# A change to a kernel

A Trainium2 kernel in raw Bass for eight cores. Each change is traced through the code before it is run; then its result is given, and at the end why.

## The inputs

From the reference program:

~~~python
kernel_name = 'mk_prb_d1_jaxref_r4_2d4126'
~~~

The reference program's inputs, by name, type and shape, before any split over the cores:

~~~text
L0_attn_x: float32 [8, 512, 256]
L0_attn_W_q: float32 [256, 256]
L0_attn_b_q: float32 [256]
L0_attn_W_k: float32 [256, 256]
L0_attn_b_k: float32 [256]
L0_attn_W_v: float32 [256, 256]
L0_attn_b_v: float32 [256]
L0_attn_W_o: float32 [256, 256]
L0_attn_b_o: float32 [256]
L0_attn_rel_k_table: float32 [5, 16]
L0_attn_rel_v_table: float32 [5, 16]
L0_ffn_W_r: float32 [256, 256]
L0_ffn_W_k: float32 [256, 256]
L0_ffn_W_v: float32 [256, 256]
L0_ffn_mu_r: float32 [256]
L0_ffn_mu_k: float32 [256]
~~~

## The kernel

This version passes the check below. Parts that the changes do not touch are left out, as marked.

~~~python
from contextlib import ExitStack
import numpy as np
import concourse.bass as bass
from concourse import mybir
F32 = mybir.dt.float32
F16 = mybir.dt.float16
ALU = mybir.AluOpType
AX = mybir.AxisListType
ACT = mybir.ActivationFunctionType
CORES = 8
P = 128
SEQ, E = 512, 256
HEADS, HD = 16, 16
CH = E // P
TB = SEQ // P
GROUP = 4
NG = HEADS // GROUP
PAIRS = HEADS // 2
SCALE = 0.25
M_UNIT = 64.0
TWO_UNITS = float(np.full(2, M_UNIT, np.float16).view(np.float32)[0])
MASKED = -1e30
EPS = 1e-5
M_ROW = 3 * HD
APART = 64
KEY_AT = [768, 0, 512, 384]
HEAD_COLS = 1280
STACK_ROWS = 64
SETS = [(pair, 1) for pair in range(PAIRS)]
SET_OF = list(range(PAIRS))
EARLY_SETS = 2
SHIFT = 112
(B_Q, B_K, B_V, REL_0, REL_1, REL_2, MU_R, MU_K, REL_V0) = range(0, 18, 2)
COLS = 18
WARM_UP = 12
STEPS = 64
LAST = 128
FILLS = [[(0, 0)], [(3, 384), (1, 0)], [(2, 0)]]
PV_ORDER = [0, 1, 3, 2]
POOL_ORDER = [
# ... lines 41 to 50 left out
SP_ORDER = [
# ... lines 52 to 57 left out
PE_AT = {
# ... lines 59 to 76 left out
ACT_AT = {
# ... lines 78 to 92 left out
DVE_AT = {
# ... lines 94 to 101 left out
def mixer_block(nc, x, w_qk_in, w_rest_in, cols_in_dram, rows_in_dram, out):
    with ExitStack() as ctx:
        def sb(name, shape, dt=F32):
            return ctx.enter_context(nc.sbuf_tensor(name, shape, dt))
        def sem(name):
            return ctx.enter_context(nc.semaphore(name))
        x_nat = sb("x_nat", [P, TB, E])
        w_qk = sb("w_qk", [P, 2, CH, E])
        w_rest = sb("w_rest", [P, 5, CH, E])
        cols = sb("cols", [P, COLS])
        rows = sb("rows", [P, E + 3 * HD])
        w_v, w_o = w_rest[:, 0], w_rest[:, 4]
        b_o_all = rows[:, 0:E]
        rel_v_all = rows[:, E:].rearrange("p (r d) -> p r d", d=HD)
        zeros = sb("zeros", [P, SEQ], F16)
        ident = sb("ident", [P, P])
# ... lines 118 to 126 left out
        v_bias = sb("v_bias", [P, CH])
        rel_v_own, rel_v_prev = sb("rel_v_own", [P, HD]), sb("rel_v_prev", [P, HD])
        stats, mean_var = sb("stats", [P, TB, 6]), sb("mean_var", [P, TB, 2])
        root, rstd = sb("root", [P, TB]), sb("rstd", [P, TB])
        xn = sb("xn", [P, TB, E])
        xf = sb("xf", [P, CH, SEQ + 1])
        qh, ql, kh, kl = (sb(n, [P, CH, SEQ], F16) for n in ("qh", "ql", "kh", "kl"))
        q_pair = sb("q_pair", [P, 4, SEQ], F16)
        q_stack = sb("q_stack", [P, PAIRS, SEQ], F16)
        k_stack = sb("k_stack", [P, PAIRS, SEQ], F16)
        split_q = [nc.dram_tensor(f"split_q{c}", (2 * P, SEQ), F16, kind="Internal").ap() for c in range(CH)]
        split_k = [nc.dram_tensor(f"split_k{c}", (2 * P, SEQ), F16, kind="Internal").ap() for c in range(CH)]
# ... lines 139 to 145 left out
        band_sum = [sb(f"band_sum{g}", [P, GROUP, TB]) for g in range(NG)]
        band_a, band_b = sb("band_a", [P, TB, GROUP, HD]), sb("band_b", [P, TB, GROUP, HD])
        band_v = [sb(f"band_v{g}", [P, TB, GROUP, HD]) for g in range(NG)]
        v0 = sb("v0", [P, TB, HEADS, 2 * HD])
        v_own, v_next, v_prev = (sb(n, [P, TB, E]) for n in ("v_own", "v_next", "v_prev"))
        oT = [sb(f"oT{g}", [P, SEQ]) for g in range(NG)]
        denom, inv = ([sb(f"{n}{g}", [P, TB, GROUP]) for g in range(NG)] for n in ("denom", "inv"))
        num = [sb(f"num{g}", [P, TB, GROUP, HD]) for g in range(NG)]
        y = xn
        yT = sb("yT", [P, CH, SEQ])
        dx, xr, xk = (sb(n, [P, CH, SEQ]) for n in ("dx", "xr", "xk"))
        ffn_act = sb("ffn_act", [P, CH, SEQ])
        gate = dx[:, :, :].rearrange("p c n -> p (c n)").rearrange("p (t n) -> p t n", n=E)
        w_sum = sb("w_sum", [P, TB, E])
        result = w_sum
        probs = [sb(f"probs{i}", [P, GROUP, HEAD_COLS]) for i in (1, 0)][::-1]
        qf, kf = sb("qf", [P, CH, SEQ]), sb("kf", [P, CH, SEQ])
        k_own, k_prev = sb("k_own", [P, CH, SEQ]), sb("k_prev", [P, CH, SEQ])
        band_prod = sb("band_prod", [P, CH, 2, SEQ])
        def psum(name, *shape):
            return ctx.enter_context(nc.psum_tensor(name, [P, *shape], F32))
        bank = [psum(f"bank{i}", SEQ) for i in range(3)]
        fill_banks = psum("fill_banks", 3, SEQ)
        bank += [fill_banks[:, i, :] for i in range(3)] + [psum(f"bank{i}", SEQ) for i in (6, 7)]
        max_bank, fill_bank, o_bank, turn = bank[0:3], bank[3:6], bank[6], bank[7]
        xn_bank = {(0, 0): bank[6], (1, 0): bank[7], (0, 1): bank[5], (1, 1): bank[1]}
        proj_bank = {(0, 0): bank[4], (1, 0): bank[5], (0, 1): bank[6], (1, 1): bank[7]}
        ffn_k_bank, gate_bank, ffn_v_bank, attn_bank, y_bank = (
            (o_bank, o_bank), (o_bank, o_bank), (turn, turn), (bank[1], bank[2]), (bank[3], turn))
        x_in = [sem(f"x_in{j}") for j in range(2)]
        w_in = [sem(f"w_{n}_in") for n in ("k", "q", "v", "ffn_o")]
        stack_ends, ones_ready = sem("stack_ends"), sem("ones_ready")
        cols_in, rows_in = sem("cols_in"), sem("rows_in")
        warm_ready, ident_ready, consts_ready, cols_ready, rows_ready = (
            sem(n) for n in ("warm_ready", "ident_ready", "consts_ready", "cols_ready", "rows_ready"))
        stats_made, aggr_made, roots_made, rstd_made, xn_made, xn_turned = (
            sem(n) for n in ("stats_made", "aggr_made", "roots_made", "rstd_made", "xn_made", "xn_turned"))
        xf_act, xf_dve = sem("xf_act"), sem("xf_dve")
        proj_made = [sem("k_made"), sem("q_made")]
        kh_made, kf_made, qf_made, qh_made, q_masked, q_masked_act = (
            sem(n) for n in ("kh_made", "kf_made", "qf_made", "qh_made", "q_masked", "q_masked_act"))
        k_near_made = sem("k_near_made")
        low_made, split_stored, stack_loaded = [sem("k_low_made"), sem("q_low_made")], [], []
        for c in range(CH):
            split_stored.append([sem(f"stored_{n}{c}") for n in ("kh", "qh", "kl", "ql")])
            stack_loaded.append(sem(f"stack_loaded{c}"))
        prod_made, pairs_summed, band_taken, beside_made = (
            sem(n) for n in ("prod_made", "pairs_summed", "band_taken", "beside_made"))
        max_scored = [sem("first_max_scored"), sem("second_max_scored")]
        max_taken, m_rounded, m_turned, m_copied, band_shifted, band_exped = (
# ... lines 196 to 204 left out
            sem(n) for n in ("band_step", "band_values", "heads_turned", "heads_taken", "denom_made", "inv_made",
                             "y_made"))
        y_turned, yT_stored, yT_end_stored, attn_made, summed = (
            sem(n) for n in ("y_turned", "yT_stored", "yT_end_stored", "attn_made", "summed"))
        dx_made, xk_made, xr_made, ffn_k_made, relu_made, squared, gate_made, tanh_made = (
            sem(n) for n in ("dx_made", "xk_made", "xr_made", "ffn_k_made", "relu_made", "squared", "gate_made",
                             "tanh_made"))
        ffn_v_made, ffn_taken, residual_made, ffn_added = (
            sem(n) for n in ("ffn_v_made", "ffn_taken", "residual_made", "ffn_added"))
        out_stored = sem("out_stored")
        def heads_of(s):
            first, n = SETS[s]
            return 2 * first, 2 * (first + n)
        def in_chunk(s):
            lo, hi = heads_of(s)
            return lo // 8, slice(lo % 8, lo % 8 + hi - lo)
        block = ctx.enter_context(nc.Block())
        @block.sync
        def _(sp):
            x_rows = x.rearrange("(t p) e -> p t e", p=P)
            for j in range(2):
                sp.dma_start(x_nat[:, 2 * j:2 * j + 2, :], x_rows[:, 2 * j:2 * j + 2, :]).then_inc(x_in[j], 16)
            for n in (1, 0):
                sp.dma_start(w_qk[:, n], w_qk_in[:, n]).then_inc(w_in[n], 16)
            sp.dma_start(cols[:, :], cols_in_dram).then_inc(cols_in, 16)
            sp.dma_start(rows[:, :], rows_in_dram).then_inc(rows_in, 16)
            sp.wait_ge(x_in[0], 16)
            sp.wait_ge(x_in[1], 16)
            sp.dma_start(w_rest[:, 0:1], w_rest_in[:, 0:1]).then_inc(w_in[2], 16)
            sp.wait_ge(w_in[0], 16)
            sp.wait_ge(w_in[1], 16)
            sp.dma_start(w_rest[:, 1:5], w_rest_in[:, 1:5]).then_inc(w_in[3], 16)
            def store(c, n):
                src, dst, ready, value = ((kh, split_k, kh_made, c + 1), (qh, split_q, qh_made, c + 1),
                                          (kl, split_k, low_made[0], c + 1), (ql, split_q, low_made[1], c + 1))[n]
                half = n // 2
                sp.wait_ge(ready, value)
                sp.dma_start(dst[c][P * half:P * (half + 1), :], src[:, c, :]).then_inc(split_stored[c][n], 16)
            def load(c, part, b):
                stored, stack, src, slab, halves = (((0,), k_stack, split_k, 0, 1), ((1,), q_stack, split_q, 2, 1),
                                                    ((0, 2), k_stack, split_k, 1, 2), ((1, 3), q_stack, split_q, 0, 2))[part]
                sp.wait_ge(stack_ends, 2)
                for n in stored:
                    sp.wait_ge(split_stored[c][n], 16)
                rows = src[c].rearrange("(l b e i) t -> b l e (i t)", l=2, b=2, i=4)
                at = APART * b + HD * slab
                sp.dma_start(stack[at:at + HD * halves, 4 * c:4 * c + 4, :].rearrange("p i t -> p (i t)"),
                             rows[b, 0:halves]).then_inc(stack_loaded[c], 16)
            def store_m(s):
                sp.wait_ge(m_copied, s + 1)
                sp.dma_start(q_stack[M_ROW::APART, s, :].rearrange("b (t q) -> b t q", q=P),
                             mT[s][:, :]).then_inc(m_row[s], 16)
            def shift(n):
                if n == 0:
                    sp.wait_ge(v_sides_made, 2)
                    sp.wait_ge(consts_ready, 5)
                dst, src = ((v_prev[1:SHIFT + 1, :, :], v_next[0:SHIFT, :, :]), (v_prev[SHIFT + 1:P, :, :], v_next[SHIFT:P - 1, :, :]),
                            (v_prev[0:1, 1:TB, :], v_next[P - 1:P, 0:TB - 1, :]))[n]
                sp.dma_start(dst, src).then_inc(v_shifted, 16)
            jobs = dict(store=store, load=load, m=store_m, shift=shift)
            for job, *args in SP_ORDER:
                jobs[job](*args)
            out_rows = out.rearrange("(t p) e -> p t e", p=P)
            for j in range(2):
                sp.wait_ge(summed, j + 1)
                sp.dma_start(out_rows[:, 2 * j:2 * j + 2, :], result[:, 2 * j:2 * j + 2, :]).then_inc(out_stored, 16)
            sp.wait_ge(out_stored, 32)
        @block.gpsimd
        def _(pool):
            nc.gpsimd.memset(zeros[:, :].bitcast(F32), 0.0).then_inc(warm_ready, 1)
            nc.gpsimd.memset(eps_col[:, :], EPS).then_inc(warm_ready, 1)
            nc.gpsimd.memset(ident[:, :], 0.0).then_inc(ident_ready, 1)
            nc.gpsimd.memset(xf[:, :, 0:1], 0.0).then_inc(warm_ready, 1)
            pool.wait_ge(ident_ready, 1)
            nc.gpsimd.affine_select(out=ident[:, :], in_=ident[:, :], compare_op=ALU.not_equal, fill=1.0, base=0,
                                    pattern=[[-1, P]], channel_multiplier=1).then_inc(ident_ready, 1)
            for stack, value in ((q_stack, 0.0), (k_stack, TWO_UNITS)):
                nc.gpsimd.memset(stack[:, :, :].rearrange("p h t -> p (h t)").bitcast(F32), value).then_inc(stack_ends, 1)
            nc.gpsimd.memset(key_mask[:, :], 0.0).then_inc(consts_ready, 1)
            pool.wait_ge(consts_ready, 1)
            nc.gpsimd.affine_select(out=key_mask[:, :], in_=key_mask[:, :], compare_op=ALU.is_ge, fill=MASKED,
                                    base=SEQ - P - 2, pattern=[[-1, SEQ]], channel_multiplier=1).then_inc(consts_ready, 1)
            pool.wait_ge(cols_in, 16)
            for dst, b, rel in ((k_bias, B_K, REL_0), (k_own_bias, B_K, REL_2), (k_prev_bias, B_K, REL_1), (v_bias, B_V, REL_V0)):
                nc.gpsimd.tensor_tensor(dst[:, :], cols[:, b:b + CH], cols[:, rel:rel + CH], ALU.add).then_inc(cols_ready, 1)
            for dst, a in ((rest_r, MU_R), (rest_k, MU_K)):
                nc.gpsimd.tensor_scalar(dst[:, :], cols[:, a:a + CH], -1.0, 1.0, ALU.mult,
                                        ALU.add).then_inc(cols_ready, 1)
            nc.gpsimd.memset(band_prod[:, :, 1, 0:1], MASKED / HD).then_inc(consts_ready, 1)
            nc.gpsimd.memset(v0[:, :, :, HD:2 * HD], 1.0).then_inc(consts_ready, 1)
            nc.gpsimd.tensor_copy(ident16[:, :], ident[:, :]).then_inc(ident_ready, 1)
            pool.wait_ge(ident_ready, 3)
# ... lines 297 to 300 left out
            pool.wait_ge(rows_in, 16)
            for dst, r in ((rel_v_own, 2), (rel_v_prev, 1)):
                nc.gpsimd.tensor_tensor(dst[:, :], rel_v_all[:, r, :], rel_v_all[:, 0, :],
                                        ALU.subtract).then_inc(rows_ready, 1)
            pool.wait_ge(cols_ready, 6)
            pool.wait_ge(rows_ready, 2)
            def low_half(c, n):
                whole, high, low, made, high_made = ((kf, kh, kl, kf_made, kh_made), (qf, qh, ql, qf_made, qh_made))[n]
                pool.wait_ge(made, c + 1)
                pool.wait_ge(high_made, c + 1)
                nc.gpsimd.tensor_tensor(low[:, c, :], whole[:, c, :], high[:, c, :], ALU.subtract).then_inc(low_made[n], 1)
            def band_product(c, a):
                pool.wait_ge(k_near_made, 2 * c + 1 + a)
                pool.wait_ge(qf_made, c + 1)
                if a == 0:
                    made = nc.gpsimd.tensor_tensor(band_prod[:, c, 0, :], k_own[:, c, :], qf[:, c, :], ALU.mult)
                else:
                    made = nc.gpsimd.tensor_tensor(band_prod[:, c, 1, 1:SEQ], k_prev[:, c, 0:SEQ - 1], qf[:, c, 1:SEQ], ALU.mult)
                made.then_inc(prod_made, 1)
            def value_sides(n):
                dst, rel = ((v_next, rel_v_prev), (v_own, rel_v_own))[n]
                wide = [P, TB * HEADS, HD]
                pool.wait_ge(v_taken, 2)
                nc.gpsimd.tensor_tensor(dst[:, :, :].rearrange("p t (h d) -> p (t h) d", d=HD),
                                        v0[:, :, :, 0:HD].rearrange("p t h d -> p (t h) d"),
                                        rel[:, :].unsqueeze(1).to_broadcast(wide), ALU.add).then_inc(v_sides_made, 2)
            def mask(pair, j):
                pool.wait_ge(probs_made, 5 * pair + (2, 4, 5, 4)[j])
                width = P if j == TB - 1 else P + 1
                part = probs[pair // 2 % 2][:, 2 * (pair % 2):2 * (pair % 2) + 2, KEY_AT[j]:KEY_AT[j] + width]
                nc.gpsimd.affine_select(out=part, in_=part, compare_op=ALU.is_ge, fill=0.0, base=-2,
                                        pattern=[[0, 2], [1, width]], channel_multiplier=-1).then_inc(probs_masked, 1)
            def near_values(g, step):
                hs = slice(GROUP * g, GROUP * (g + 1))
                own_e, prev_e = band_exp[:, 0, hs, :], band_exp[:, 1, hs, :]
                cs = slice(GROUP * g * HD, GROUP * (g + 1) * HD)
                own = v_own[:, :, cs].rearrange("p t (h d) -> p t h d", d=HD)
                prev = v_prev[:, :, cs].rearrange("p t (h d) -> p t h d", d=HD)
                wide = [P, TB, GROUP, HD]
                if step == 0:
                    pool.wait_ge(band_exped, 2 * g + 2)
                    nc.gpsimd.tensor_tensor(band_sum[g][:, :, :], own_e, prev_e, ALU.add).then_inc(band_step, 1)
                elif step == 1:
                    pool.wait_ge(v_sides_made, 4)
                    if g > 0:
                        pool.wait_ge(band_values, g)
                    nc.gpsimd.tensor_tensor(band_a[:, :, :, :], own, own_e.rearrange("p h t -> p t h").unsqueeze(3).to_broadcast(wide),
                                            ALU.mult).then_inc(band_step, 1)
                elif step == 2:
                    pool.wait_ge(v_shifted, 48)
                    nc.gpsimd.tensor_tensor(band_b[:, :, :, :], prev, prev_e.rearrange("p h t -> p t h").unsqueeze(3).to_broadcast(wide),
                                            ALU.mult).then_inc(band_step, 1)
                else:
                    pool.wait_ge(band_step, 3 * g + 3)
                    nc.gpsimd.tensor_tensor(band_v[g][:, :, :, :], band_a[:, :, :, :], band_b[:, :, :, :],
                                            ALU.add).then_inc(band_values, 1)
            def residual(j):
                w = slice(2 * j, 2 * j + 2)
                nc.gpsimd.tensor_tensor(w_sum[:, w, :], x_nat[:, w, :], b_o_all.unsqueeze(1).to_broadcast([P, 2, E]),
                                        ALU.add).then_inc(residual_made, 1)
            def add_ffn(j):
                w = slice(2 * j, 2 * j + 2)
                pool.wait_ge(ffn_taken, j + 1)
                pool.wait_ge(residual_made, j + 1)
                nc.gpsimd.tensor_tensor(w_sum[:, w, :], w_sum[:, w, :], gate[:, w, :], ALU.add).then_inc(ffn_added, 1)
            jobs = dict(low=low_half, prod=band_product, sides=value_sides, mask=mask, near=near_values, residual=residual,
                        add_ffn=add_ffn)
            for job, *args in POOL_ORDER:
                jobs[job](*args)
        @block.scalar
        def _(act):
            act.wait_ge(warm_ready, 3)
            nc.scalar.activation(table_of_sqrt[:, :], eps_col[:, :], ACT.Sqrt)
            for j in range(2):
                act.wait_ge(aggr_made, j + 1)
                nc.scalar.activation(root[:, 2 * j:2 * j + 2], mean_var[:, 2 * j:2 * j + 2, 1], ACT.Sqrt,
                                     bias=eps_col[:, 0:1]).then_inc(roots_made, 1)
            nc.scalar.activation(table_of_exp[:, :], eps_col[:, :], ACT.Exp)
            for j in range(2):
                act.wait_ge(xn_turned, j + 1)
                at = 1 + 2 * P * j
                nc.scalar.activation(xf[:, 0, at:at + 2 * P], xn_bank[0, j][:, 0:2 * P], ACT.Copy).then_inc(xf_act, 1)
            def take_k(c):
                act.wait_ge(proj_made[0], c + 1)
                act.wait_ge(cols_ready, 6)
                for dst, made in ((kh, kh_made), (kf, kf_made)):
                    nc.scalar.activation(dst[:, c, :], proj_bank[0, c][:, :], ACT.Identity,
                                         bias=k_bias[:, c:c + 1]).then_inc(made, 1)
            def take_k_near(c):
                for dst, bias in ((k_own, k_own_bias), (k_prev, k_prev_bias)):
                    nc.scalar.activation(dst[:, c, :], proj_bank[0, c][:, :], ACT.Identity,
                                         bias=bias[:, c:c + 1]).then_inc(k_near_made, 1)
            def take_q(c):
                act.wait_ge(proj_made[1], c + 1)
                act.wait_ge(cols_in, 16)
                for dst, made in ((qh, qh_made), (qf, qf_made)):
                    nc.scalar.activation(dst[:, c, :], proj_bank[1, c][:, :], ACT.Identity,
                                         bias=cols[:, B_Q + c:B_Q + c + 1]).then_inc(made, 1)
            def take_band(c):
                act.wait_ge(pairs_summed, c + 1)
                nc.scalar.activation(band[c][:, :, :, :].rearrange("p t a h -> p (t a h)"), turn[:, 0:2 * 8 * TB],
                                     ACT.Copy).then_inc(band_taken, 1)
            def mask_pair(i):
                nc.scalar.activation(q_pair[:, i, :], qh[:, 0, :], ACT.Copy, scale=pair_ones[:, i:i + 1]).then_inc(q_masked_act, 1)
            def take_v(j):
                act.wait_ge(v_made, j + 1)
                nc.scalar.activation(v0[:, 2 * j:2 * j + 2, :, 0:HD], fill_bank[j][:, :].rearrange("p (t h d) -> p t h d", t=2, d=HD),
                                     ACT.Copy).then_inc(v_taken, 1)
            def take_m(s):
                lo, hi = heads_of(s)
                act.wait_ge(m_turned, s + 1)
                nc.scalar.activation(mT[s][:, :], turn[0:(hi - lo) * TB, 0:P // 2].bitcast(F16), ACT.Copy).then_inc(m_copied, 1)
                if s < EARLY_SETS:
                    act.wait_ge(m_copied, s + 1)
                    nc.scalar.dma_start(q_stack[M_ROW::APART, s, :].rearrange("b (t q) -> b t q", q=P),
                                        mT[s][:, :]).then_inc(m_row[s], 16)
            def exp_band(s):
                lo, hi = heads_of(s)
                act.wait_ge(band_shifted, s + 1)
                nc.scalar.activation(band_exp[:, :, lo:hi, :], band_arg[:, :, lo:hi, :], ACT.Exp,
                                     scale=SCALE).then_inc(band_exped, 1)
            def take_oT(g):
                act.wait_ge(o_added, g + 1)
                nc.scalar.activation(oT[g][:, :], o_bank[:, :], ACT.Copy).then_inc(o_taken, 1)
            def take_yT(c):
                act.wait_ge(y_turned, 2 + c)
                tokens = slice(0, SEQ // (1 + c))
                nc.scalar.activation(yT[:, c, tokens], y_bank[1 - c][:, tokens], ACT.Identity, bias=v_bias[:, c:c + 1]).then_inc(yT_stored, 1)
            def relu(c):
                act.wait_ge(ffn_k_made, c + 1)
                nc.scalar.activation(ffn_act[:, c, :], ffn_k_bank[c][:, :], ACT.Relu, scale=0.5).then_inc(relu_made, 1)
            def tanh(j):
                act.wait_ge(gate_made, j + 1)
                nc.scalar.activation(gate[:, 2 * j:2 * j + 2, :].rearrange("p t n -> p (t n)"), gate_bank[j][:, :],
                                     ACT.Tanh, scale=0.5).then_inc(tanh_made, 1)
            def exp_fill(pair, f):
                g, first = pair // 2, 2 * (pair % 2)
                if f == 0 and pair % 2 == 0 and g >= 2:
                    act.wait_ge(o_added, g - 1)
                if f == 4:
# ... lines 441 to 444 left out
                else:
                    b, j = f % 2, f // 2
                    act.wait_ge(scored[b], 3 * pair + 1 + j)
                    dst, src = probs[g % 2][:, first + b, KEY_AT[j]:KEY_AT[j] + SEQ], fill_bank[f % 3][:, :]
                nc.scalar.activation(dst, src, ACT.Exp, scale=SCALE).then_inc(probs_made, 1)
            jobs = dict(take_k=take_k, take_k_near=take_k_near, take_q=take_q, band=take_band, mask_pair=mask_pair, v=take_v, m_row=take_m,
                        band_exp=exp_band, exp=exp_fill, oT=take_oT, yT=take_yT, relu=relu, tanh=tanh)
# ... lines 452 to 461 left out
        def _(dve):
# ... lines 463 to 466 left out
            for j in range(2):
                dve.wait_ge(x_in[j], 16)
                for t in (2 * j, 2 * j + 1):
                    last = nc.vector.bn_stats(stats[:, t, :], x_nat[:, t, :])
                last.then_inc(stats_made, 1)
                dve.wait_ge(stats_made, j + 1)
                for t in (2 * j, 2 * j + 1):
                    last = nc.vector.bn_aggr(mean_var[:, t, :], stats[:, t, :])
                last.then_inc(aggr_made, 1)
            for j in range(2):
                dve.wait_ge(roots_made, j + 1)
# ... lines 478 to 483 left out
            for j in range(2):
                dve.wait_ge(xn_turned, j + 1)
                at = 1 + 2 * P * j
                nc.vector.tensor_copy(xf[:, 1, at:at + 2 * P], xn_bank[1, j][:, 0:2 * P]).then_inc(xf_dve, 1)
            def mix(c, dst, rest, made):
                dve.wait_ge(dx_made, c + 1)
                nc.vector.scalar_tensor_tensor(dst[:, c, :], dx[:, c, :], rest[:, c:c + 1], xf[:, c, 1:SEQ + 1], ALU.mult,
                                               ALU.add).then_inc(made, 1)
            dve.wait_ge(xf_act, 2)
            dve.wait_ge(xf_dve, 2)
            for c in range(CH):
                nc.vector.tensor_tensor(dx[:, c, :], xf[:, c, 0:SEQ], xf[:, c, 1:SEQ + 1], ALU.subtract).then_inc(dx_made, 1)
            dve.wait_ge(cols_ready, 6)
            for c in range(CH):
# ... lines 498 to 503 left out
            def near_max(c, step):
                if step == 0:
                    dve.wait_ge(band_taken, c + 1)
                    made = nc.vector.tensor_tensor(beside[c][:, :, :], band[c][:, :, 0, :], band[c][:, :, 1, :], ALU.max)
                else:
                    dve.wait_ge(beside_made, 2 * c + 1)
                    made = nc.vector.tensor_scalar(beside[c][:, :, :], beside[c][:, :, :], -1.0 / M_UNIT, None, ALU.mult)
                made.then_inc(beside_made, 1)
            def settle(s):
                c, eight = in_chunk(s)
                first, n = SETS[s]
                dve.wait_ge(max_taken, 8 * (first + n))
                dve.wait_ge(beside_made, 2 * c + 2)
                nc.vector.scalar_tensor_tensor(m16[s][:, :, :], mx[s][:, :, :], -1.0 / M_UNIT,
                                               beside[c][:, :, eight].rearrange("p t h -> p h t"),
                                               ALU.mult, ALU.min).then_inc(m_rounded, 1)
            def shift_band(s):
                c, eight = in_chunk(s)
                lo, hi = heads_of(s)
                dve.wait_ge(m_rounded, s + 1)
                for a in range(2):
                    last = nc.vector.scalar_tensor_tensor(band_arg[:, a, lo:hi, :], m16[s][:, :, :], M_UNIT,
                                                          band[c][:, :, a, eight].rearrange("p t h -> p h t"),
                                                          ALU.mult, ALU.add)
                last.then_inc(band_shifted, 1)
            def take_heads(g):
                src = turn[:, :].rearrange("p (t h d) -> p t h d", t=TB, h=GROUP)
                dve.wait_ge(heads_turned, g + 1)
                dve.wait_ge(band_values, g + 1)
                nc.vector.tensor_tensor(denom[g][:, :, :], src[:, :, :, HD], band_sum[g][:, :, :].rearrange("p h t -> p t h"),
                                        ALU.add).then_inc(denom_made, 1)
                nc.vector.tensor_tensor(num[g][:, :, :, :], src[:, :, :, 0:HD], band_v[g][:, :, :, :],
                                        ALU.add).then_inc(heads_taken, 1)
            def invert(g):
                dve.wait_ge(denom_made, g + 1)
                nc.vector.reciprocal(inv[g][:, :, :], denom[g][:, :, :]).then_inc(inv_made, 1)
            def normalise(g):
                dve.wait_ge(inv_made, g + 1)
                dve.wait_ge(heads_taken, g + 1)
                nc.vector.tensor_tensor(y[:, :, GROUP * g * HD:GROUP * (g + 1) * HD].rearrange("p t (h d) -> p t h d", d=HD),
                                        num[g][:, :, :, :], inv[g][:, :, :].unsqueeze(3).to_broadcast([P, TB, GROUP, HD]),
                                        ALU.mult).then_inc(y_made, 1)
            def take_yT_end():
                dve.wait_ge(y_turned, 4)
                tokens = slice(SEQ // 2, SEQ)
                nc.vector.tensor_scalar(yT[:, 1, tokens], turn[:, tokens], v_bias[:, 1:2], None, ALU.add).then_inc(yT_end_stored, 1)
            def square(c):
                dve.wait_ge(relu_made, c + 1)
                nc.vector.scalar_tensor_tensor(ffn_act[:, c, :], ffn_k_bank[c][:, :], 0.0, ffn_act[:, c, :], ALU.max,
                                               ALU.mult).then_inc(squared, 1)
            def take_ffn(j):
                dve.wait_ge(ffn_v_made, j + 1)
                dve.wait_ge(tanh_made, j + 1)
                half = gate[:, 2 * j:2 * j + 2, :].rearrange("p t n -> p (t n)")
                nc.vector.scalar_tensor_tensor(half, half, 1.0, ffn_v_bank[j][:, :], ALU.add, ALU.mult).then_inc(ffn_taken, 1)
            def take_out(j):
                dve.wait_ge(attn_made, j + 1)
                dve.wait_ge(ffn_added, j + 1)
                w = slice(2 * j, 2 * j + 2)
                nc.vector.tensor_tensor(result[:, w, :].rearrange("p t n -> p (t n)"), attn_bank[j][:, :],
                                        w_sum[:, w, :].rearrange("p t n -> p (t n)"), ALU.add).then_inc(summed, 1)
            jobs = dict(beside=near_max, settle=settle, shift=shift_band, denom=take_heads, invert=invert,
                        normalise=normalise, yT_end=take_yT_end, square=square, ffn=take_ffn, out=take_out)
            for n in range(LAST):
                if n < STEPS:
                    pair, b, qb = n // 8, n % 2, TB - 1 - n % 8 // 2
                    s = SET_OF[pair]
                    width = P * (qb + 1)
                    dve.wait_ge(max_scored[b], n // 2 + 1)
                    nc.vector.tensor_tensor_reduce(out=max_bank[n % 3][:, 0:width], in0=max_bank[n % 3][:, 0:width],
                                                   in1=key_mask[:, SEQ - width:SEQ], scale=1.0, scalar=MASKED,
                                                   op0=ALU.add, op1=ALU.max,
                                                   accum_out=mx[s][:, 2 * (pair - SETS[s][0]) + b, qb:qb + 1]).then_inc(max_taken, 1)
                for job, *args in DVE_AT.get(n, ()):
                    jobs[job](*args)
        @block.tensor
        def _(pe):
            pe.wait_ge(warm_ready, 1)
            for _ in range(WARM_UP):
                nc.tensor.matmul(max_bank[0][:, :], zeros[:, 0:P], zeros[:, :], start=True, stop=True)
            pe.wait_ge(ident_ready, 2)
            for t in range(TB):
                pe.wait_ge(xn_made, t + 1)
                for c in range(CH):
                    last = nc.tensor.transpose(xn_bank[c, t // 2][:, P * (t % 2):P * (t % 2 + 1)], xn[:, t, P * c:P * (c + 1)], ident[:, :])
                if t % 2 == 1:
                    last.then_inc(xn_turned, 1)
            pe.wait_ge(warm_ready, 3)
            pe.wait_ge(xf_act, 2)
            pe.wait_ge(xf_dve, 2)
            def project(n, c, ci):
                if ci == 0 and c == 0:
                    pe.wait_ge(w_in[n], 16)
                last = nc.tensor.matmul(proj_bank[n, c][:, :], w_qk[:, n, ci, P * c:P * (c + 1)], xf[:, ci, 1:SEQ + 1],
                                        start=(ci == 0), stop=(ci == CH - 1))
                if ci == CH - 1:
                    last.then_inc(proj_made[n], 1)
            def values(i):
                t, ci = i // CH, i % CH
                if i == 0:
                    pe.wait_ge(w_in[2], 16)
                    pe.wait_ge(k_near_made, 2)
                    pe.wait_ge(qf_made, 1)
                last = nc.tensor.matmul(fill_bank[t // 2][:, E * (t % 2):E * (t % 2 + 1)], xf[:, ci, 1 + P * t:1 + P * (t + 1)],
                                        w_v[:, ci, :], start=(ci == 0), stop=(ci == CH - 1))
                if i % 4 == 3:
                    last.then_inc(v_made, 1)
            def sum_pairs(c, t):
                if t == 0:
                    pe.wait_ge(prod_made, 2 * c + 2)
                    pe.wait_ge(consts_ready, 3)
                    pe.wait_ge(ones_ready, 2)
                    pe.wait_ge(*TURN_FREE["pairs", c])
                for a in range(2):
                    at = 8 * (2 * t + a)
                    last = nc.tensor.matmul(turn[:, at:at + 8], band_prod[:, c, a, P * t:P * (t + 1)], head_ones[:, 0:8],
                                            start=True, stop=True)
                if t == TB - 1:
                    last.then_inc(pairs_summed, 1)
            TURN_FREE = {
                ("pairs", 0): (qf_made, 2), ("m", 0): (band_taken, 1), ("m", 1): (m_copied, 1), ("pairs", 1): (m_copied, 2),
# ... lines 625 to 629 left out
            def turn_m(s):
                n = SETS[s][1]
                pe.wait_ge(m_rounded, s + 1)
                pe.wait_ge(*TURN_FREE["m", s])
                if s == 0:
                    pe.wait_ge(ident_ready, 3)
                nc.tensor.transpose(turn[0:2 * n * TB, 0:P // 2].bitcast(F16), m16[s][:, :, :].rearrange("p h t -> p (h t)"),
                                    ident16[:, :]).then_inc(m_turned, 1)
            def turn_heads(g):
                pe.wait_ge(o_taken, g + 1)
                pe.wait_ge(*TURN_FREE["heads", g])
                for t in range(TB):
                    last = nc.tensor.transpose(turn[:, P * t:P * (t + 1)], oT[g][:, P * t:P * (t + 1)], ident[:, :])
                last.then_inc(heads_turned, 1)
            def turn_y(c, j):
                pe.wait_ge(y_made, 2 * c + 2)
                if c == 1 and j == 0:
                    pe.wait_ge(probs_made, 5 * PAIRS - 1)
                else:
                    pe.wait_ge(*TURN_FREE["y", c])
                for t in (2 * j, 2 * j + 1):
                    last = nc.tensor.transpose((y_bank[0] if c == 1 and j == 0 else turn)[:, P * t:P * (t + 1)],
                                               y[:, t, P * c:P * (c + 1)], ident[:, :])
                last.then_inc(y_turned, 1)
            def ffn_keys(c, ci):
                if ci == 0:
                    pe.wait_ge(*((k_near_made, 4) if c == 0 else (squared, 1)))
                    pe.wait_ge(xk_made, CH)
                    pe.wait_ge(w_in[3], 16)
                last = nc.tensor.matmul(ffn_k_bank[c][:, :], w_rest[:, 1, ci, P * c:P * (c + 1)], xk[:, ci, :],
                                        start=(ci == 0), stop=(ci == CH - 1))
                if ci == CH - 1:
                    last.then_inc(ffn_k_made, 1)
            def gates(i):
                t, ci = i // CH, i % CH
                if i == 0:
                    pe.wait_ge(xr_made, CH)
                    pe.wait_ge(squared, 2)
                if i == 4:
                    pe.wait_ge(tanh_made, 1)
                last = nc.tensor.matmul(gate_bank[t // 2][:, E * (t % 2):E * (t % 2 + 1)],
                                        xr[:, ci, P * t:P * (t + 1)], w_rest[:, 2, ci, :], start=(ci == 0), stop=(ci == CH - 1))
                if i % 4 == 3:
                    last.then_inc(gate_made, 1)
            def ffn_values(i):
                t, ci = i // CH, i % CH
                if i == 0:
                    pe.wait_ge(squared, 2)
                if i % 4 == 0:
                    pe.wait_ge(*TURN_FREE["ffn_v", i // 4])
                last = nc.tensor.matmul(ffn_v_bank[t // 2][:, E * (t % 2):E * (t % 2 + 1)],
                                        ffn_act[:, ci, P * t:P * (t + 1)], w_rest[:, 3, ci, :], start=(ci == 0), stop=(ci == CH - 1))
                if i % 4 == 3:
                    last.then_inc(ffn_v_made, 1)
            def project_out(i):
                ci, j = i // 2, i % 2
                if ci == 0 and j == 0:
                    pe.wait_ge(max_taken, STEPS)
                if j == 0:
                    pe.wait_ge(yT_stored, ci + 1)
                elif ci == 1:
                    pe.wait_ge(yT_end_stored, 1)
                for t in (2 * j, 2 * j + 1):
                    last = nc.tensor.matmul(attn_bank[j][:, E * (t % 2):E * (t % 2 + 1)], yT[:, ci, P * t:P * (t + 1)],
                                            w_o[:, ci, :], start=(ci == 0 and t % 2 == 0), stop=(ci == CH - 1),
                                            skip_group_check=True)
                if ci == CH - 1:
                    last.then_inc(attn_made, 1)
            def max_scores(n):
                pair, b, qb = n // 8, n % 2, TB - 1 - n % 8 // 2
                qs, ks = slice(P * qb, P * (qb + 1)), slice(0, P * (qb + 1))
                if n == 0:
                    pe.wait_ge(kh_made, 1)
                if n == STEPS // 2:
                    pe.wait_ge(stack_loaded[1], 16 * 8)
                if n < STEPS // 2 and n % 8 == 0:
                    pe.wait_ge(*((q_masked, 1) if pair == 0 else (q_masked_act, pair)))
                if n >= 3:
                    pe.wait_ge(max_taken, n - 2)
                if pair < 4:
                    rows = slice(APART * b, APART * (b + 1))
                    query, keys = q_pair[rows, pair, qs], kh[rows, 0, ks]
                else:
                    rows = slice(APART * b, APART * b + M_ROW)
                    query, keys = q_stack[rows, pair, qs], k_stack[rows, pair, ks]
                nc.tensor.matmul(max_bank[n % 3][:, ks], query, keys, start=True, stop=True).then_inc(max_scored[b], 1)
            def fill(pair, f):
                if f == 0:
                    pe.wait_ge(stack_loaded[pair // 4], 16 * 8)
                    pe.wait_ge(m_row[pair], 16)
                    if pair == 0:
# ... lines 721 to 723 left out
                for j, col in FILLS[f]:
                    for b in range(2):
                        rows = slice(APART * b, APART * b + STACK_ROWS)
                        last = nc.tensor.matmul(fill_bank[(2 * f + b) % 3][:, col:col + SEQ - P * j],
                                                k_stack[rows, pair, P * j:P * (j + 1)], q_stack[rows, pair, P * j:SEQ],
                                                start=True, stop=True)
                        if (j, col) == FILLS[f][-1]:
                            last.then_inc(scored[b], 1)
            def weigh_values(g, j):
                pe.wait_ge(probs_masked, 8 * g + 5 + PV_ORDER.index(j))
                if j == PV_ORDER[0]:
                    if g == 0:
                        pe.wait_ge(tanh_made, 2)
                        pe.wait_ge(consts_ready, 4)
                    else:
                        pe.wait_ge(o_taken, g)
                for i in range(GROUP):
                    last = nc.tensor.matmul(o_bank[32 * i:32 * (i + 1), P * j:SEQ], v0[:, j, GROUP * g + i, :],
                                            probs[g % 2][:, i, KEY_AT[j]:KEY_AT[j] + SEQ - P * j], start=(j == PV_ORDER[0]),
                                            stop=(j == PV_ORDER[-1]), skip_group_check=True)
                if j == PV_ORDER[-1]:
                    last.then_inc(o_added, 1)
            jobs = dict(proj=project, v=values, pairs=sum_pairs, m=turn_m, heads=turn_heads, yT=turn_y,
                        fill=fill, pv=weigh_values, ffn_k=ffn_keys, gate=gates, ffn_v=ffn_values, o=project_out)
            for n, c, ci in ((1, 0, 0), (1, 0, 1), (0, 0, 0), (0, 0, 1)):
                project(n, c, ci)
            for n in range(LAST):
                if n < STEPS:
                    max_scores(n)
                for job, *args in PE_AT.get(n, ()):
                    jobs[job](*args)
def kernel(L0_attn_x, L0_attn_W_q, L0_attn_b_q, L0_attn_W_k, L0_attn_b_k, L0_attn_W_v, L0_attn_b_v, L0_attn_W_o,
           L0_attn_b_o, L0_attn_rel_k_table, L0_attn_rel_v_table, L0_ffn_W_r, L0_ffn_W_k, L0_ffn_W_v, L0_ffn_mu_r,
           L0_ffn_mu_k):
    import concourse.bacc as bacc
    from concourse.bass_utils import run_bass_kernel_spmd
    def by_channel(w):
        return np.asarray(w).reshape(CH, P, E).transpose(1, 0, 2)
    def column(v):
        return np.asarray(v).reshape(CH, P).T
    apart = np.arange(E).reshape(CH, PAIRS // CH, 2, HD).transpose(0, 2, 3, 1).reshape(-1)
    w_qk = np.stack([by_channel(np.asarray(L0_attn_W_k)[:, apart]), by_channel(np.asarray(L0_attn_W_q)[:, apart])], axis=1)
    w_rest = np.stack([by_channel(L0_attn_W_v), by_channel(np.asarray(L0_ffn_W_k).T), by_channel(np.asarray(L0_ffn_W_r).T),
                       by_channel(np.asarray(L0_ffn_W_v).T), by_channel(L0_attn_W_o)], axis=1)
    rel_k = [np.tile(np.asarray(L0_attn_rel_k_table)[r], HEADS)[apart] for r in range(3)]
    cols = np.concatenate([column(v) for v in (np.asarray(L0_attn_b_q)[apart], np.asarray(L0_attn_b_k)[apart], L0_attn_b_v, *rel_k, L0_ffn_mu_r, L0_ffn_mu_k,
                                              np.tile(np.asarray(L0_attn_rel_v_table)[0], HEADS))], axis=1)
    row = np.concatenate([np.asarray(L0_attn_b_o), np.asarray(L0_attn_rel_v_table)[0:3].reshape(-1)])
    rows = np.broadcast_to(row, (P, row.size))
    shared = {n: np.ascontiguousarray(a) for n, a in (("w_qk_dram", w_qk), ("w_rest_dram", w_rest), ("cols_dram", cols), ("rows_dram", rows))}
    x = np.asarray(L0_attn_x)
    nc = bacc.Bacc("TRN2", target_bir_lowering=False, num_devices=CORES, dynamic_dma_scratch_size=4096)
    args = [nc.dram_tensor("x_dram", (SEQ, E), F32, kind="ExternalInput").ap()]
    args += [nc.dram_tensor(n, a.shape, F32, kind="ExternalInput").ap() for n, a in shared.items()]
    args.append(nc.dram_tensor("out_dram", (SEQ, E), F32, kind="ExternalOutput").ap())
    mixer_block(nc, *args)
    run = run_bass_kernel_spmd(nc, [{"x_dram": np.ascontiguousarray(x[b]), **shared} for b in range(CORES)],
                               core_ids=list(range(CORES)))
    return np.stack([run.results[b]["out_dram"] for b in range(CORES)])
~~~

## The check

Each version is built for the chip and then run in the instruction-level simulator with its race detector on. The run must end, and the outputs must be finite and agree with the reference within bounds. A version can fail by a data race, a semaphore race, a deadlock, NaN or inf, wrong values, a read of memory that it has not written, or a refusal by the build. The simulator fills memory that was never written with NaN and refuses most reads of bytes that still belong to an earlier tile. The race detector takes semaphore waits and drains, with what follows from them, as order. Queue order serves between TensorE's matmuls and transposes, except in the row-tile case below; on another engine it does not order a compute instruction's write after an earlier compute instruction's read, whatever the distance. It also counts as data races, when nothing orders them, two engines on one PSUM bank and 32-partition quadrant, reads included; two matmuls from different row tiles of one tiling mode into one bank and quadrant; and two Pool instructions in which different Q7 cores both read or both write the same 16 partitions, the cores being counted from each operand's start partition. A wait on an engine's compute instruction covers its earlier compute instructions. Most reads of SBUF or PSUM bytes last written under another tensor's name are refused, padding included.

## Change 1, to the kernel above

~~~diff
--- before.py
+++ after.py
@@ -168,7 +168,7 @@
         fill_banks = psum("fill_banks", 3, SEQ)
         bank += [fill_banks[:, i, :] for i in range(3)] + [psum(f"bank{i}", SEQ) for i in (6, 7)]
         max_bank, fill_bank, o_bank, turn = bank[0:3], bank[3:6], bank[6], bank[7]
-        xn_bank = {(0, 0): bank[6], (1, 0): bank[7], (0, 1): bank[5], (1, 1): bank[1]}
+        xn_bank = {(0, 0): bank[6], (1, 0): bank[7], (0, 1): bank[3], (1, 1): bank[1]}
         proj_bank = {(0, 0): bank[4], (1, 0): bank[5], (0, 1): bank[6], (1, 1): bank[7]}
         ffn_k_bank, gate_bank, ffn_v_bank, attn_bank, y_bank = (
             (o_bank, o_bank), (o_bank, o_bank), (turn, turn), (bank[1], bank[2]), (bank[3], turn))
@@ -226,7 +226,6 @@
                 sp.dma_start(x_nat[:, 2 * j:2 * j + 2, :], x_rows[:, 2 * j:2 * j + 2, :]).then_inc(x_in[j], 16)
             for n in (1, 0):
                 sp.dma_start(w_qk[:, n], w_qk_in[:, n]).then_inc(w_in[n], 16)
-            sp.dma_start(cols[:, :], cols_in_dram).then_inc(cols_in, 16)
             sp.dma_start(rows[:, :], rows_in_dram).then_inc(rows_in, 16)
             sp.wait_ge(x_in[0], 16)
             sp.wait_ge(x_in[1], 16)
@@ -239,17 +238,19 @@
                                           (kl, split_k, low_made[0], c + 1), (ql, split_q, low_made[1], c + 1))[n]
                 half = n // 2
                 sp.wait_ge(ready, value)
-                sp.dma_start(dst[c][P * half:P * (half + 1), :], src[:, c, :]).then_inc(split_stored[c][n], 16)
+                sp.dma_start(dst[c].rearrange("(r l i) t -> l r i t", l=2, i=4)[half], src[:, c, :]).then_inc(split_stored[c][n], 16)
             def load(c, part, b):
-                stored, stack, src, slab, halves = (((0,), k_stack, split_k, 0, 1), ((1,), q_stack, split_q, 2, 1),
-                                                    ((0, 2), k_stack, split_k, 1, 2), ((1, 3), q_stack, split_q, 0, 2))[part]
+                stored, stack, src, slab = (((0,), k_stack, split_k, 0), ((1, 3), q_stack, split_q, 0),
+                                            ((1,), q_stack, split_q, 2), ((2,), k_stack, split_k, 2))[part]
                 sp.wait_ge(stack_ends, 2)
                 for n in stored:
                     sp.wait_ge(split_stored[c][n], 16)
-                rows = src[c].rearrange("(l b e i) t -> b l e (i t)", l=2, b=2, i=4)
-                at = APART * b + HD * slab
-                sp.dma_start(stack[at:at + HD * halves, 4 * c:4 * c + 4, :].rearrange("p i t -> p (i t)"),
-                             rows[b, 0:halves]).then_inc(stack_loaded[c], 16)
+                halves = src[c].rearrange("(b e l i) t -> l b e (i t)", b=2, l=2, i=4)
+                rows = (halves[0, b].unsqueeze(1).to_broadcast([HD, 2, 4 * SEQ]),
+                        src[c].rearrange("(b r i) t -> b r (i t)", b=2, i=4)[b], halves[0, b], halves[1, b])[part]
+                at, height = APART * b + HD * slab, (2 * HD, 2 * HD, HD, HD)[part]
+                sp.dma_start(stack[at:at + height, 4 * c:4 * c + 4, :].rearrange("p i t -> p (i t)"),
+                             rows).then_inc(stack_loaded[c], 16)
             def store_m(s):
                 sp.wait_ge(m_copied, s + 1)
                 sp.dma_start(q_stack[M_ROW::APART, s, :].rearrange("b (t q) -> b t q", q=P),
@@ -369,6 +370,7 @@
                 jobs[job](*args)
         @block.scalar
         def _(act):
+            nc.scalar.dma_start(cols[:, :], cols_in_dram).then_inc(cols_in, 16)
             act.wait_ge(warm_ready, 3)
             nc.scalar.activation(table_of_sqrt[:, :], eps_col[:, :], ACT.Sqrt)
             for j in range(2):
@@ -589,11 +591,19 @@
                 if t % 2 == 1:
                     last.then_inc(xn_turned, 1)
             pe.wait_ge(warm_ready, 3)
-            pe.wait_ge(xf_act, 2)
-            pe.wait_ge(xf_dve, 2)
+            for j in range(2):
+                pe.wait_ge(xf_act, j + 1)
+                pe.wait_ge(xf_dve, j + 1)
+                for n in (1, 0):
+                    if j == 0:
+                        pe.wait_ge(w_in[n], 16)
+                    tokens = slice(2 * P * j, 2 * P * (j + 1))
+                    for ci in range(CH):
+                        last = nc.tensor.matmul(proj_bank[n, 0][:, tokens], w_qk[:, n, ci, 0:P],
+                                                xf[:, ci, 1 + 2 * P * j:1 + 2 * P * (j + 1)], start=(ci == 0), stop=(ci == CH - 1))
+                    if j == 1:
+                        last.then_inc(proj_made[n], 1)
             def project(n, c, ci):
-                if ci == 0 and c == 0:
-                    pe.wait_ge(w_in[n], 16)
                 last = nc.tensor.matmul(proj_bank[n, c][:, :], w_qk[:, n, ci, P * c:P * (c + 1)], xf[:, ci, 1:SEQ + 1],
                                         start=(ci == 0), stop=(ci == CH - 1))
                 if ci == CH - 1:
@@ -745,8 +755,6 @@
                     last.then_inc(o_added, 1)
             jobs = dict(proj=project, v=values, pairs=sum_pairs, m=turn_m, heads=turn_heads, yT=turn_y,
                         fill=fill, pv=weigh_values, ffn_k=ffn_keys, gate=gates, ffn_v=ffn_values, o=project_out)
-            for n, c, ci in ((1, 0, 0), (1, 0, 1), (0, 0, 0), (0, 0, 1)):
-                project(n, c, ci)
             for n in range(LAST):
                 if n < STEPS:
                     max_scores(n)
~~~

### Trace

1. The hunks, in order.
- `xn_bank[0, 1]` moves from `bank[5]` to `bank[3]`, which is `fill_banks[:, 0, :]`.
- SP loses the `cols` DMA (`cols_in`).
- `store` changes its DRAM rows in `split_q` and `split_k`. `load` renumbers its parts, with new waits on `split_stored`, new sources and new heights in `k_stack` and `q_stack`.
- ACT gains the `cols` DMA as its first instruction.
- PE replaces two full `xf` waits with a loop over halves j that projects chunk 0 in 256-column halves. `project` loses its `w_in` waits.
- The four `project(n, 0, ci)` calls before the main loop are removed.

2. Bank move. `turn` for t = 2, 3 of chunk 0 now writes bank 3. Nothing printed uses bank 3 earlier, since the warm-up writes `max_bank[0][:, :]`, bank 0. ACT reads bank 3 in `xf[:, 0, at:at + 2 * P], xn_bank[0, j]` for j = 1, after `xn_turned` 2. The next PE writer is `values`, for t = 0 and 1 in `fill_bank[0]`. PE has by then passed `pe.wait_ge(xf_act, 2)` in the new loop, so that read has finished.

3. Is PE in a bank that ACT or DVE is still reading when j = 0 projects? At that time PE has `xf_act` ≥ 1 and `xf_dve` ≥ 1, and writes `proj_bank[1, 0]` (bank 5), then `proj_bank[0, 0]` (bank 4). ACT may be reading bank 3 and DVE bank 1 for j = 1. The Trainium skill's PSUM page puts collisions per bank and quadrant, and these are four different banks. With the old bank 5 there would have been a clash; the move in step 2 removes it.

4. Bytes read by the halves. For j = 0 the moving operand is `xf[:, ci, 1:257]`. ACT writes chunk 0 columns 1..256 with `xf_act` 1, and DVE writes chunk 1 of the same columns with `xf_dve` 1. For j = 1 it is 257..512, after both reach 2. Column 0, the Pool memset, is not read here. The waits of `w_in[1]` and `w_in[0]` stand in the loop at j = 0, before the first matmul of each n, and each DMA loads the whole `w_qk[:, n]`. A later `project(n, 1, ci)` therefore needs no wait of its own for weights. Its banks 6 and 7 held `xn_bank[0, 0]` and `[1, 0]`, read before `xf_act` 1 and `xf_dve` 1.

5. Does `start` at j = 1 damage the first half? The sequence in bank 5 is: columns 0:256 ci 0 (start), ci 1 (stop); bank 4 likewise; then bank 5 columns 256:512 ci 0 (start), ci 1 (stop). The Trainium skill's PSUM page says that `first_mm` clears bits over the bank, not data. The first half gets no further accumulation, so its sum stays. Each output is 256 fp32, 1 KiB, inside one bank.

6. `proj_made`. Each n increments once, on the j = 1, ci = 1 matmul. `take_k(0)` waits `proj_made[0]` ≥ 1 and `take_q(0)` waits `proj_made[1]` ≥ 1; PE completes matmuls in program order, so both halves are covered. Chunk 1 brings each count to 2, as before. After `proj_made[1]` fires, ACT may read bank 5 while PE writes bank 4: different banks.

7. The `cols` DMA. ACT may issue a plain DMA (HWDGE). It is the only writer of `cols`, waits for nothing, and still brings `cols_in` to 16. Pool (`pool.wait_ge(cols_in, 16)`) and `take_q` wait for that value, and `take_k` uses `cols_ready`. No cycle arises.

8. Store layout. The host order `apart` makes partition p = 64b + 4e + i. `"(r l i) t -> l r i t"` gives row 8r + 4l + i, with r = p // 4 = 16b + e. So kh partition 0 goes to row 0, partition 5 to row 9, partition 127 to row 251; kl partition 127 goes to row 255. Halves 0 and 1 occupy disjoint rows and together fill all 256. The destination has shape [32, 4, 512] against [128, 512]: 65536 elements each. The previous `rows[b, 0:halves]` of [2, 16, 2048] against [32, 2048] shows that the builder takes unlike shapes of equal count.

9. Load layout. `"(b e l i) t"` is row 128b + 8e + 4l + i, the same numbering.
- Part 0: [16, 2, 2048] with a repeated middle dimension puts kh[e] on partitions 64b + 2e and 64b + 2e + 1. A repeated DRAM source is allowed.
- Part 1: row 128b + 4r + i with r = 2e + l puts qh[e] on 64b + 2e and ql[e] on 64b + 2e + 1.
- Part 2: qh[e] on 64b + 32 + e.
- Part 3: kl[e] on the same rows of `k_stack`.

For b = 1, e = 15 parts 0 and 1 end at partition 95, parts 2 and 3 at 111; `M_ROW` 48 + 64 = 112 stays free.

10. Is the score unchanged? Rows 0..31 give kh·qh + kh·ql, rows 32..47 give kl·qh. The former slabs were kh, kh, kl against qh, ql, qh: the same three products, in another summation order. Row 48 still pairs the rounded maximum with `TWO_UNITS`. `max_scores` for pairs 4 to 7 reads 48 rows, exactly these.

11. Waits for the loads. Part 0 reads l = 0 of `split_k` (store 0), part 1 reads both l of `split_q` (stores 1 and 3), part 2 l = 0 of `split_q` (store 1), part 3 l = 1 of `split_k` (store 2). The list `((0,), (1, 3), (1,), (2,))` matches. The SBUF targets are disjoint, and all follow `sp.wait_ge(stack_ends, 2)`. Two b and four parts keep eight DMAs per chunk, agreeing with `stack_loaded` ≥ 128.

12. Could SP block itself? Part 1 now needs store 3 and part 3 needs only store 2, where part 1 formerly needed store 1 alone. SP runs in `SP_ORDER`, whose entries are left out. A `load(c, 1, b)` placed before `store(c, 3)` would hang, since the store that it awaits would never be issued; with the stores first there is no cycle. The printed lines do not show such a placement, so this remains a risk, not a finding.

13. Do interleaved rows make a DRAM race? A store of kl can run beside a part 0 load of kh. Rows 8r + 4 + i and 8r + i never coincide, so no byte is shared.

14. Weighing. No printed access lacks its order, and the arithmetic is preserved. The riskiest new access is the j = 0 projection into banks 5 and 4 during the second-half copies; `(0, 1): bank[3]` closes it. The open risk is the renumbered part 1 against the unseen `SP_ORDER`, which would be a deadlock. The forecast is a pass.

Verdict before the run: it passes the check (chance of passing: 75 in 100).

### Result

The version passed the check.

## Why change 1 passed

A near version failed with a data race:

~~~text
PsumBankConflict: PSUM bank conflict (core 0): PE WRITE(fill_banks) and the earlier Activation READ(fill_banks) both use PSUM bank 5, partitions 0-31, and nothing orders them: the earlier instruction is Activation instruction #7 and engine PE is only synchronized with Activation instructions through #6.
Prior Instruction I-338 : ACT Activation wait:S[xn_turned]>=2 out=[dt.float32@xf_set+257:[[1026, 128], [1, 256]]] in=[dt.float32@fill_banks_set+1024:[[1536, 128], [1, 256]], 0, 1, 0] func=ActivationFunctionType.Copy  update:S[xf_act]++1
[cut]
~~~

From that version to this one:

~~~diff
--- before.py
+++ after.py
@@ -169,5 +169,5 @@
         bank += [fill_banks[:, i, :] for i in range(3)] + [psum(f"bank{i}", SEQ) for i in (6, 7)]
         max_bank, fill_bank, o_bank, turn = bank[0:3], bank[3:6], bank[6], bank[7]
-        xn_bank = {(0, 0): bank[6], (1, 0): bank[7], (0, 1): bank[5], (1, 1): bank[1]}
+        xn_bank = {(0, 0): bank[6], (1, 0): bank[7], (0, 1): bank[3], (1, 1): bank[1]}
         proj_bank = {(0, 0): bank[4], (1, 0): bank[5], (0, 1): bank[6], (1, 1): bank[7]}
         ffn_k_bank, gate_bank, ffn_v_bank, attn_bank, y_bank = (
~~~

The easiest place to break was the new half-wise projection. At j = 0 PE waits, besides `w_in`, only for `xf_act` 1 and `xf_dve` 1, then writes `proj_bank[1, 0]` (`bank[5]`) and `proj_bank[0, 0]` (`bank[4]`). ACT's second copy may still be reading `xn_bank[0, 1]`, and DVE's `xn_bank[1, 1]`. With `(0, 1): bank[3]` and `(1, 1): bank[1]`, those reads are in other banks.

The near version kept `(0, 1): bank[5]`. Its message names PE WRITE and Activation READ in bank 5, partitions 0-31. I-338 reads `fill_banks_set+1024`: 1024 fp32 is two banks of 512, so `fill_banks[:, 2]`, which is `bank[5]`. It waits `xn_turned` >= 2 and writes from column 257, so it is the j = 1 copy. PE was synchronized only through Activation #6, which is as far as its wait for `xf_act` 1 reaches.

The deciding rule is in the Trainium skill's PSUM page and the message: two engines on one bank and quadrant need an order, whichever columns they touch. The kernel before the change also read `bank[5]`, but there `pe.wait_ge(xf_act, 2)` preceded every projection.

On a chip. No chip run of this version is shown, and a pass in the simulator leaves that open.

The trace in hindsight. The forecast was right, decided by step 3, which names the `bank[5]` clash that the message confirms. No step's conclusion proves false, but step 2 uses a wrong name: `turn` is `bank[7]` in the code, and the writes to bank 3 are the `nc.tensor.transpose` calls into `xn_bank[0, 1]`. The recount agrees: rows 9, 251 and 255 in step 8, partitions 95 and 111 in step 9, eight loads of 16 making 128 in step 11.

Step 12 rested on the left-out `SP_ORDER`; the pass settles that no `load(c, 1, b)` hangs before `store(c, 3)`. Step 2's "next PE writer" depends on the left-out `PE_AT`, but any main-loop writer follows `pe.wait_ge(xf_act, 2)`. The pass also settles that the builder accepted the repeated-source load of step 9.

To carry over. When a full wait on PSUM copies is split into halves so that matmuls start earlier, list the banks that the copies not yet awaited still read, and check that the early matmuls write none of them in the same quadrants.
